# A change to a kernel

A Trainium2 kernel in raw Bass. Each change is traced through the code before it is run; then its result is given, and at the end why.

## The inputs

From the reference program:

~~~python
kernel_name = 'mk_dlrm_tower_d1_rec_r8_466c62'
~~~

The reference program's inputs, by name, type and shape:

~~~text
dense_ctx: float32 [512, 16]
ids: int32 [512, 32]
tbl_0: float32 [125000, 64]
tbl_1: float32 [125000, 64]
tbl_2: float32 [125000, 64]
tbl_3: float32 [1000, 64]
tbl_4: float32 [12500, 64]
tbl_5: float32 [12500, 64]
tbl_6: float32 [1250, 64]
tbl_7: float32 [12500, 64]
tbl_8: float32 [1250, 64]
tbl_9: float32 [1000, 64]
tbl_10: float32 [1000, 64]
tbl_11: float32 [1000, 64]
tbl_12: float32 [12500, 64]
tbl_13: float32 [1250, 64]
tbl_14: float32 [1250, 64]
tbl_15: float32 [1250, 64]
tbl_16: float32 [1000, 64]
tbl_17: float32 [12500, 64]
tbl_18: float32 [12500, 64]
tbl_19: float32 [12500, 64]
tbl_20: float32 [1250, 64]
tbl_21: float32 [1250, 64]
tbl_22: float32 [1250, 64]
tbl_23: float32 [1250, 64]
tbl_24: float32 [1000, 64]
tbl_25: float32 [1250, 64]
tbl_26: float32 [1250, 64]
tbl_27: float32 [1000, 64]
tbl_28: float32 [1000, 64]
tbl_29: float32 [1250, 64]
tbl_30: float32 [1250, 64]
tbl_31: float32 [1250, 64]
W_top1: float32 [208, 512]
b_top1: float32 [512]
W_top2: float32 [512, 256]
b_top2: float32 [256]
W_top3: float32 [256, 1]
L0_rec_w0: float32 [128, 1024]
L0_rec_b0: float32 [128]
L0_rec_w1: float32 [128, 2048]
L0_rec_b1: float32 [128]
~~~

## The kernel

This version passes the check below.

~~~python
from contextlib import ExitStack
import concourse.bass as bass
from concourse import mybir
import numpy as np
F32 = mybir.dt.float32
F32R = mybir.dt.float32r
I32 = mybir.dt.int32
ALU = mybir.AluOpType
ACT = mybir.ActivationFunctionType
AX_X = mybir.AxisListType.X
P = 128
B, F, D = 512, 32, 64
H = 64
NC = B // P
ND = 4
N = ND * P
G = NC * D // ND
GC = D // ND
T1, T2 = 4, 16
XROWS = 48
BAND = 2 * F + 3
SLOTS = 5
GA = 6
LOADS = 6
P_NAMES = ["P0", "P1"]
Q_NAMES = ["Q%d" % j for j in range(T2 // 2)]
FILLED = Q_NAMES[2:]
LAST = G - 1
MODES = {
    "A": dict(P0="V", P1="F", S="V", Q0="F", Q1="V", Q2="F", Q3="V", Q4="F", Q5="V", Q6="F", Q7="V"),
    "B": dict(P0="V", P1="P", S="V", Q0="P", Q1="V", Q2="P", Q3="P", Q4="V", Q5="P", Q6="F", Q7="P"),
}
V_LAG = 2
LEAD = 3
def mode(g, name):
    return MODES["A" if g < GA else "B"][name]
def pairs(g):
    return (P_NAMES if g < LAST else []) + (Q_NAMES if g >= 0 else [])
def events(kind, g):
    if kind in ("mult", "used"):
        return pairs(g)
    if kind == "hi":
        return [n for n in pairs(g) if mode(g, n) != "F"]
    if kind in ("lo_v", "lo_p"):
        return [n for n in pairs(g) if mode(g, n) == kind[-1].upper()]
    if kind in ("slo_v", "slo_p"):
        return ["S"] if g < LAST and mode(g, "S") == kind[-1].upper() else []
    if kind == "fill":
        return FILLED if g >= 0 else []
    raise ValueError(kind)
def back(g, name, by):
    at, rel = pairs(g).index(name) - by, 0
    while at < 0:
        rel -= 1
        if g + rel < -1:
            return None
        at += len(pairs(g + rel))
    return rel, pairs(g + rel)[at]
def slot(g, name):
    return (sum(len(pairs(i)) for i in range(-1, g)) + pairs(g).index(name)) % SLOTS
class Step:
    def __init__(self, g, reg=None, reg0=0):
        self.g, self.reg, self.reg0 = g, reg, reg0
    def affine(self, value, per):
        return value if self.reg is None else self.reg * (2 * per) + (value - per * self.reg0)
    def count(self, kind, rel=0, name=None):
        g = self.g + rel
        before = sum(len(events(kind, i)) for i in range(-1, g))
        own = events(kind, g)
        value = before + (len(own) if name is None else own.index(name) + 1)
        return self.affine(value, len(events(kind, self.g)))
    def nth(self, rel=0, per=1, off=0):
        return self.affine(per * (self.g + rel + 1) + off, per)
def need(eng, sem, value):
    if not isinstance(value, int) or value > 0:
        eng.wait_ge(sem, value)
def steps(eng, body):
    start, end = GA + 4, LAST - 1
    for g in range(start):
        body(Step(g))
    with eng.Fori(start // 2, end // 2) as turn:
        for u in range(2):
            body(Step(start + u, turn, start))
    for g in range(end, G):
        body(Step(g))
def view(t, offset, dims):
    whole = t[:]
    return bass.AP(tensor=whole.tensor, offset=offset, ap=[list(whole.ap[0])] + [list(d) for d in dims])
def dlrm_tower(nc, dense_ctx, ids, tables, W_top1, b_top1, W_top2, b_top2, W_top3, w0, b0, w1, b1,
               eye, band_const, out):
    with ExitStack() as ctx:
        def sb(name, shape, dt=F32):
            return ctx.enter_context(nc.sbuf_tensor(name, shape, dt))
        def sem(name):
            return ctx.enter_context(nc.semaphore(name))
        emb = sb("emb", [P, F, NC, D])
        idx = sb("idx", [P, NC, F], I32)
        wf = sb("wf", [P, T1 + T2, P])
        wh = sb("wh", [P, T1 + T2, P], F32R)
        wl = sb("wl", [P, T1 + T2, P], F32R)
        wSf = sb("wSf", [P, P])
        wS = sb("wS", [P, P], F32R)
        ident = sb("ident", [P, P])
        bandf = sb("bandf", [P, BAND])
        spread = sb("spread", [P, len(FILLED) * 2, P], F32R)
        bias0 = sb("bias0", [P, 1])
        bias1 = sb("bias1", [P, 1])
        xd = sb("xd", [P, 2, LOADS, N])
        xs = sb("xs", [P, 2, N], F32R)
        xf = sb("xf", [F, N])
        stage = sb("stage", [P, ND, 3, F])
        zf = sb("zf", [P, SLOTS, 2, N])
        zh = sb("zh", [P, SLOTS, 2, N], F32R)
        zl = sb("zl", [P, SLOTS, 2, N], F32R)
        zSf = sb("zSf", [P, N])
        zS = sb("zS", [P, 2, N], F32R)
        hid = sb("hid", [P, 2, N])
        dir1 = sb("dir1", [P, N])
        dir2 = sb("dir2", [P, 2, N])
        acc1 = sb("acc1", [P, NC, N])
        acc2 = sb("acc2", [P, NC, N])
        wt1a = sb("wt1a", [P, B])
        wt1b = sb("wt1b", [P, B])
        wt1c = sb("wt1c", [16, B])
        wt2 = sb("wt2", [P, 4, 256])
        wt3 = sb("wt3", [P, 2])
        bt1 = sb("bt1", [P, 4])
        bt2 = sb("bt2", [P, 2])
        dense = sb("dense", [P, NC, 16])
        denseT = sb("denseT", [16, B])
        xd_flat = xd[:].rearrange("p a t n -> p (a t n)")
        w0_twice = xd_flat[:, 0:2048]
        w0_ext = xd_flat[:, 2048:4096]
        w1_nat = xd_flat[:, 4096:6144]
        zf_flat = zf[:].rearrange("p a t n -> p (a t n)")
        w1_ext = zf_flat[:, 0:4096]
        sym = zf_flat[:, 4096:4096 + 512]
        sym16 = zf_flat[:, 4608:4608 + 128]
        acc2_flat = acc2[:].rearrange("p c n -> p (c n)")
        w1_rot = acc2_flat
        zsum1, zsum2 = zf_flat[:, 0:512], zf_flat[:, 512:1024]
        act1 = zf_flat[:, 1024:3072].rearrange("p (m n) -> p m n", m=4)
        act2 = zf_flat[:, 3072:4096].rearrange("p (m n) -> p m n", m=2)
        yrow = zf_flat[0:1, 4096:4608]
        px = ctx.enter_context(nc.psum_tensor("px", [P, 4, N], F32))
        py1 = ctx.enter_context(nc.psum_tensor("py1", [P, N], F32))
        py2 = ctx.enter_context(nc.psum_tensor("py2", [P, N], F32))
        pt = ctx.enter_context(nc.psum_tensor("pt", [P, ND, P], F32))
        pw = ctx.enter_context(nc.psum_tensor("pw", [P, N], F32))
        x_dram = nc.dram_tensor("x_dram", [2, XROWS, N], F32, kind="Internal").ap()
        ids_in = sem("ids_in")
        consts_in = sem("consts_in")
        cin_in = sem("cin_in")
        top_in = sem("top_in")
        gathered = [sem("gathered%d" % c) for c in range(NC)]
        zeroed = sem("zeroed")
        w_doubled = sem("w_doubled")
        w_turned = sem("w_turned")
        w_high = sem("w_high")
        w_low = sem("w_low")
        s_low = sem("s_low")
        stage_hi = sem("stage_hi")
        stage_lo = sem("stage_lo")
        turned = sem("turned")
        xf_ready = sem("xf_ready")
        xs_ready = sem("xs_ready")
        x_stored = sem("x_stored")
        x_loaded = [sem("x_loaded0"), sem("x_loaded1")]
        mult = sem("mult")
        hi = sem("hi")
        lo_v = sem("lo_v")
        lo_p = sem("lo_p")
        used = sem("used")
        fill = sem("fill")
        s_mult = sem("s_mult")
        s_hi = sem("s_hi")
        slo_v = sem("slo_v")
        slo_p = sem("slo_p")
        y1_ready = sem("y1_ready")
        hid_ready = sem("hid_ready")
        dir1_ready = sem("dir1_ready")
        dir2_ready = sem("dir2_ready")
        acc1_v, acc1_p = sem("acc1_v"), sem("acc1_p")
        acc2_v, acc2_p = sem("acc2_v"), sem("acc2_p")
        zsum_ready = sem("zsum_ready")
        dense_turned, dense_ready = sem("dense_turned"), sem("dense_ready")
        top_mm, top_act = sem("top_mm"), sem("top_act")
        y_ready, y_out = sem("y_ready"), sem("y_out")
        lo_sem = {"V": lo_v, "P": lo_p}
        lo_kind = {"V": "lo_v", "P": "lo_p"}
        def need_low(eng, st, rel, name):
            m = mode(st.g + rel, name)
            need(eng, lo_sem[m], st.count(lo_kind[m], rel, name))
        def need_s_low(eng, st, rel):
            if st.g + rel < -1:
                return
            if mode(st.g + rel, "S") == "V":
                need(eng, slo_v, st.count("slo_v", rel))
            else:
                need(eng, slo_p, st.count("slo_p", rel))
        def pair_tiles(name):
            t = 2 * int(name[1])
            return (t, t) if name[0] == "P" else (T1 + t, t)
        def need_acc1(eng, st, rel):
            if st.g + rel < GA:
                need(eng, acc1_v, st.nth(rel))
            else:
                need(eng, acc1_p, st.nth(rel, off=-GA))
        def need_acc2(eng, st, rel):
            if st.g + rel < GA:
                need(eng, acc2_v, st.nth(rel))
            else:
                need(eng, acc2_p, st.nth(rel, off=-GA))
        def chunk_sum(acc, st, rel):
            if st.reg is None:
                return acc[:, (st.g + rel) // GC, :]
            return acc[:, bass.ds(st.nth(rel - 1) // GC, 1), :].rearrange("p a n -> p (a n)")
        def add_dir2(eng, done, st, rel):
            eng.wait_ge(dir2_ready, st.nth(rel))
            s = chunk_sum(acc2, st, rel)
            if st.g + rel > 0:
                need_acc2(eng, st, rel - 1)
            eng.tensor_tensor(s, s, dir2[:, (st.g + rel) % 2, :], ALU.add).then_inc(done, 1)
        def add_dir1(eng, done, st):
            eng.wait_ge(dir1_ready, st.nth(1))
            s = chunk_sum(acc1, st, 0)
            if st.g > 0:
                need_acc1(eng, st, -1)
            eng.tensor_tensor(s, s, dir1[:], ALU.add).then_inc(done, 2)
        block = ctx.enter_context(nc.Block())
        @block.sync
        def _(sp):
            sp.dma_start(idx[:], ids.rearrange("(c p) f -> p c f", p=P)).then_inc(ids_in, 16)
            sp.dma_start(ident[:], eye).then_inc(consts_in, 16)
            sp.dma_start(bandf[:], band_const).then_inc(consts_in, 16)
            sp.dma_start(w0_twice[:, 0:1024], w0).then_inc(cin_in, 16)
            sp.dma_start(w0_twice[:, 1024:2048], w0).then_inc(cin_in, 16)
            sp.dma_start(w1_nat, w1).then_inc(cin_in, 16)
            sp.dma_start(bias0[:], b0.rearrange("(p a) -> p a", a=1)).then_inc(consts_in, 16)
            sp.dma_start(bias1[:], b1.rearrange("(p a) -> p a", a=1)).then_inc(consts_in, 16)
            for half in range(2):
                sp.dma_start(wt1a[H * half:H * half + H, :], W_top1[0:H, :]).then_inc(top_in, 16)
            sp.dma_start(wt1b[:], W_top1[H:H + P, :]).then_inc(top_in, 16)
            sp.dma_start(wt1c[:], W_top1[H + P:H + P + 16, :]).then_inc(top_in, 16)
            sp.dma_start(wt2[:], W_top2.rearrange("(k p) n -> p k n", p=P)).then_inc(top_in, 16)
            sp.dma_start(wt3[:], W_top3.rearrange("(k p) n -> p (k n)", p=P), allow_slow_non_contiguous=True).then_inc(top_in, 16)
            sp.dma_start(bt1[:], b_top1.rearrange("(k p) -> p k", p=P), allow_slow_non_contiguous=True).then_inc(top_in, 16)
            sp.dma_start(bt2[:], b_top2.rearrange("(k p) -> p k", p=P), allow_slow_non_contiguous=True).then_inc(top_in, 16)
            sp.dma_start(dense[:], dense_ctx.rearrange("(c p) n -> p c n", p=P)).then_inc(top_in, 16)
            def load_x(st, rel):
                s = (st.g + rel) % 2
                sp.wait_ge(xf_ready, st.nth(rel))
                sp.dma_start(x_dram[s, 0:F, :], xf[:]).then_inc(x_stored, 16)
                sp.dma_start(x_dram[s, F:XROWS, :], xf[0:XROWS - F, :]).then_inc(x_stored, 16)
                sp.wait_ge(x_stored, st.nth(rel, 32))
                src = x_dram[s]
                def rows(r, dj):
                    return bass.AP(tensor=src.tensor, offset=src.offset + r * N, ap=[[dj * N, 4], [N, F], [1, N]])
                tiles = [(4, rows(0, 0)), (5, rows(16, 0))] + [(t, rows(4 * t, 1)) for t in range(T1)]
                for t, ap in tiles:
                    sp.dma_start(xd[:, s, t, :], ap).then_inc(x_loaded[s], 16)
            sp.wait_ge(w_turned, 6)
            load_x(Step(0), 0)
            load_x(Step(1), 0)
            def step(st):
                if st.g + 2 < G:
                    load_x(st, 2)
            steps(sp, step)
            sp.wait_ge(y_ready, 1)
            sp.dma_start(out.rearrange("b a -> a b"), yrow).then_inc(y_out, 16)
            sp.wait_ge(y_out, 16)
        @block.gpsimd
        def _(pool):
            pool.wait_ge(ids_in, 16)
            for c in range(NC):
                for f in range(F):
                    pool.indirect_dma_start(
                        out=emb[:, f, c, :], out_offset=None, in_=tables[f],
                        in_offset=bass.IndirectOffsetOnAxis(ap=idx[:, c, f:f + 1], axis=0),
                    ).then_inc(gathered[c], 16)
            def low(st, rel, name):
                if mode(st.g + rel, name) != "P":
                    return
                s = slot(st.g + rel, name)
                pool.wait_ge(hi, st.count("hi", rel, name))
                pool.tensor_tensor(zl[:, s], zf[:, s], zh[:, s].bitcast(F32), ALU.subtract).then_inc(lo_p, 1)
            def step(st):
                if st.g < GA:
                    return
                for name in pairs(st.g):
                    low(st, 0, name)
                    if name == "P1" and mode(st.g, "S") == "P":
                        pool.wait_ge(s_hi, st.nth(1))
                        s = (st.g + 1) % 2
                        pool.tensor_tensor(zS[H:P, s], zSf[H:P], zS[H:P, s].bitcast(F32),
                                           ALU.subtract).then_inc(slo_p, 1)
                    if name == "Q2" and st.g > GA:
                        add_dir2(pool, acc2_p, st, -1)
                    if name == "Q6" and st.g % 2 == 0 and st.g < LAST:
                        add_dir1(pool, acc1_p, st)
            pool.wait_ge(acc1_v, GA)
            pool.wait_ge(acc2_v, GA)
            steps(pool, step)
            add_dir2(pool, acc2_p, Step(LAST), 0)
        @block.scalar
        def _(act):
            banks = [px[:, 0], px[:, 1], px[:, 2], px[:, 3], pw[:]]
            for b in range(5):
                act.wait_ge(w_turned, b + 1)
                dst = slice(4 * b, 4 * b + 4)
                act.activation(wh[:, dst].rearrange("p t n -> p (t n)"), banks[b], ACT.Copy).then_inc(w_high, 1)
                act.activation(wf[:, dst].rearrange("p t n -> p (t n)"), banks[b], ACT.Copy).then_inc(w_high, 1)
            act.wait_ge(w_turned, 6)
            act.activation(wS[:], pt[:, 0, :], ACT.Copy).then_inc(w_high, 1)
            act.activation(wSf[:], pt[:, 0, :], ACT.Copy).then_inc(w_high, 1)
            act.wait_ge(consts_in, 64)
            act.wait_ge(zeroed, 1)
            def stage_x(st, rel):
                if st.g + rel >= 1:
                    act.wait_ge(turned, st.nth(rel - 1))
                cols = emb[:].rearrange("p f c d -> p f (c d)")[:, :, bass.ds(st.nth(rel - 1, ND), ND)].rearrange("p f d -> p d f")
                act.activation(stage[:, :, 2, :], cols, ACT.Copy).then_inc(stage_hi, 1)
                act.activation(stage[:, :, 0, :].bitcast(F32R), cols, ACT.Copy).then_inc(stage_hi, 1)
            def copy_xf(st, rel):
                act.wait_ge(turned, st.nth(rel))
                if st.g + rel >= 1:
                    act.wait_ge(x_stored, st.nth(rel - 1, 32))
                act.activation(xf[:], pt[2 * F:3 * F].rearrange("p a n -> p (a n)"), ACT.Copy).then_inc(xf_ready, 1)
            def copy_xs(st, rel):
                if st.g + rel >= 2:
                    act.wait_ge(fill, st.count("fill", rel - 2))
                act.activation(xs[0:2 * F, (st.g + rel) % 2], pt[0:2 * F].rearrange("p a n -> p (a n)"),
                               ACT.Copy).then_inc(xs_ready, 1)
            def high(st, name):
                if mode(st.g, name) == "F":
                    return
                s = slot(st.g, name)
                act.wait_ge(mult, st.count("mult", 0, name))
                prev = back(st.g, name, SLOTS)
                if prev is not None:
                    act.wait_ge(used, st.count("used", *prev))
                act.activation(zh[:, s], zf[:, s], ACT.Copy).then_inc(hi, 1)
            def high_s(st):
                act.wait_ge(s_mult, st.nth(1))
                if st.g >= 1:
                    act.wait_ge(y1_ready, st.nth(-1))
                act.activation(zS[:, (st.g + 1) % 2], zSf[:], ACT.Copy).then_inc(s_hi, 1)
            def finish_1(st):
                s = (st.g + 1) % 2
                act.wait_ge(y1_ready, st.nth(1))
                if st.g >= 1:
                    act.wait_ge(mult, st.count("mult", -1, "Q7"))
                act.activation(hid[0:H, s], py1[0:H], ACT.Relu, bias=bias0[0:H]).then_inc(hid_ready, 1)
                act.activation(hid[H:P, s], py1[0:H], ACT.Relu, bias=bias0[0:H]).then_inc(hid_ready, 1)
                if s == 0 and st.g >= 1:
                    need_acc1(act, st, 0)
                act.activation(dir1[H * s:H * s + H], py1[H:P], ACT.Relu, bias=bias0[H:P]).then_inc(dir1_ready, 1)
            def finish_2(st, rel):
                act.wait_ge(used, st.count("used", rel, "Q7"))
                if st.g + rel >= 2:
                    need_acc2(act, st, rel - 2)
                act.activation(dir2[:, (st.g + rel) % 2], py2[:], ACT.Relu, bias=bias1[:]).then_inc(dir2_ready, 1)
            act.wait_ge(gathered[0], 16 * F)
            act.wait_ge(s_low, 3)
            for k in range(2):
                stage_x(Step(k), 0)
                copy_xf(Step(k), 0)
                copy_xs(Step(k), 0)
            start = Step(-1)
            for name in P_NAMES:
                high(start, name)
            high_s(start)
            finish_1(start)
            def step(st):
                if st.g == GA:
                    for c in range(1, NC):
                        act.wait_ge(gathered[c], 16 * F)
                for name in pairs(st.g):
                    high(st, name)
                    if name == "P1":
                        high_s(st)
                        if st.g + 2 < G:
                            stage_x(st, 2)
                    if name == "Q1" and st.g >= 1:
                        finish_2(st, -1)
                    if name == "Q4" and st.g < LAST:
                        finish_1(st)
                    if name == "Q6" and st.g + 2 < G:
                        copy_xf(st, 2)
                    if name == "Q7" and st.g + 2 < G:
                        copy_xs(st, 2)
            steps(act, step)
            finish_2(Step(LAST), 0)
            for m in range(4):
                act.wait_ge(top_mm, m + 1)
                act.activation(act1[:, m], px[:, m], ACT.Relu, bias=bt1[:, m:m + 1]).then_inc(top_act, 1)
            for m in range(2):
                act.wait_ge(top_mm, 4 + m + 1)
                act.activation(act2[:, m], (py1, py2)[m][:], ACT.Relu, bias=bt2[:, m:m + 1]).then_inc(top_act, 1)
            act.wait_ge(top_mm, 7)
            act.activation(yrow, pw[0:1, :], ACT.Copy).then_inc(y_ready, 1)
        @block.vector
        def _(dve):
            dve.memset(xs[2 * F:P].bitcast(F32), 0.0).then_inc(zeroed, 1)
            dve.memset(acc1[:], 0.0).then_inc(zeroed, 1)
            dve.wait_ge(cin_in, 48)
            dve.tensor_copy(w0_ext.rearrange("p (h a f) -> p h a f", a=2, f=F),
                            w0_twice[:, 0:1024].rearrange("p (h a f) -> p h a f", a=1, f=F)
                            .to_broadcast([P, F, 2, F])).then_inc(w_doubled, 1)
            dve.tensor_copy(w1_ext.rearrange("p (h a f) -> p h a f", a=2, f=F),
                            w1_nat.rearrange("p (h a f) -> p h a f", a=1, f=F)
                            .to_broadcast([P, H, 2, F])).then_inc(w_doubled, 1)
            dve.wait_ge(w_doubled, 2)
            straight = view(xd, 2048, [[1, 16], [2 * F + 1, F]])
            crossed = view(xd, 0, [[F, 16], [F + 1, F]])
            dve.tensor_tensor(sym.rearrange("p (r i) -> p r i", i=F), straight, crossed, ALU.add).then_inc(w_doubled, 1)
            dve.wait_ge(w_doubled, 3)
            dve.tensor_copy(sym[:, 0:F], view(xd, 2048, [[2 * F + 1, F]])).then_inc(w_doubled, 1)
            dve.tensor_copy(sym16.rearrange("p (j i) -> p j i", i=F),
                            view(xd, 2048 + 16, [[0, 4], [2 * F + 1, F]])).then_inc(w_doubled, 1)
            for odd in range(2):
                dve.tensor_copy(w1_rot[:, 1024 * odd:1024 * odd + 1024].rearrange("p (s u i) -> p s u i", u=2, i=F),
                                view(zf, odd, [[2, 16], [2 * F * F + 1, 2], [2 * F + 1, F]])).then_inc(w_doubled, 1)
            dve.wait_ge(consts_in, 64)
            t = 2 * int(FILLED[0][1])
            for dst, n, rot in ((0, 8 - t, 4 * t), (8 - t, 8, 1)):
                dve.tensor_copy(spread[:, dst:dst + n].rearrange("p t (j i) -> p t j i", i=F),
                                view(bandf, rot, [[4, n], [1, 4], [1, F]])).then_inc(w_doubled, 1)
            for b in range(5):
                dst = slice(4 * b, 4 * b + 4)
                dve.wait_ge(w_high, 2 * b + 2)
                dve.tensor_tensor(wl[:, dst], wf[:, dst], wh[:, dst].bitcast(F32), ALU.subtract).then_inc(w_low, 1)
            dve.wait_ge(w_high, 12)
            dve.tensor_tensor(wS[32:64], wSf[32:64], wS[32:64].bitcast(F32), ALU.subtract).then_inc(s_low, 1)
            dve.tensor_tensor(wS[96:128], wSf[96:128], wS[96:128].bitcast(F32), ALU.subtract).then_inc(s_low, 1)
            dve.wait_ge(top_in, 16 * 9)
            dve.wait_ge(s_low, 2)
            dve.wait_ge(dense_turned, 1)
            dve.tensor_copy(denseT[:], pt[0:16].rearrange("p a n -> p (a n)")).then_inc(s_low, 1)
            def stage_low(st, rel):
                dve.wait_ge(stage_hi, st.nth(rel, 2))
                dve.tensor_tensor(stage[:, :, 1, :], stage[:, :, 2, :], stage[:, :, 0, :],
                                  ALU.subtract).then_inc(stage_lo, 1)
            def slot_free(st, name):
                prev = back(st.g, name, SLOTS)
                if prev is None:
                    return
                if mode(st.g + prev[0], prev[1]) == "F":
                    dve.wait_ge(used, st.count("used", *prev))
                else:
                    need_low(dve, st, *prev)
            def products(st, name):
                s = slot(st.g, name)
                _, t = pair_tiles(name)
                slot_free(st, name)
                if name[0] == "P":
                    x = (st.g + 1) % 2
                    if name == "P0":
                        dve.wait_ge(x_loaded[x], st.nth(1, 8 * LOADS, 8 * LOADS * (1 - x)))
                    left, right = xd[:, x, t:t + 2, :], xd[:, x, 4:5, :]
                else:
                    if name == "Q0":
                        dve.wait_ge(hid_ready, st.nth(0, 2))
                    if name in FILLED:
                        dve.wait_ge(fill, st.count("fill", 0, name))
                        left = px[:, t % 4:t % 4 + 2, :]
                    else:
                        left = xd[:, st.g % 2, t:t + 2, :]
                    right = hid[:, st.g % 2:st.g % 2 + 1, :]
                dve.tensor_tensor(zf[:, s], left, right.to_broadcast([P, 2, N]), ALU.mult).then_inc(mult, 1)
            def products_s(st):
                x = (st.g + 1) % 2
                need_s_low(dve, st, -1)
                dve.tensor_tensor(zSf[:], xd[:, x, 5, :], xd[:, x, 4, :], ALU.mult).then_inc(s_mult, 1)
            def low(st, rel, name):
                if mode(st.g + rel, name) != "V":
                    return
                s = slot(st.g + rel, name)
                dve.wait_ge(hi, st.count("hi", rel, name))
                dve.tensor_tensor(zl[:, s], zf[:, s], zh[:, s].bitcast(F32), ALU.subtract).then_inc(lo_v, 1)
            def low_s(st):
                if mode(st.g, "S") == "V":
                    s = (st.g + 1) % 2
                    dve.wait_ge(s_hi, st.nth(1))
                    dve.tensor_tensor(zS[H:P, s], zSf[H:P], zS[H:P, s].bitcast(F32), ALU.subtract).then_inc(slo_v, 1)
            stage_low(Step(0), 0)
            stage_low(Step(1), 0)
            dve.wait_ge(w_turned, 6)
            dve.memset(acc2[:], 0.0).then_inc(zeroed, 1)
            dve.wait_ge(zeroed, 3)
            start = Step(-1)
            products(start, "P0")
            products(start, "P1")
            products_s(start)
            low_s(start)
            def step(st):
                for name in pairs(st.g):
                    products(st, name)
                    if name == "P1":
                        products_s(st)
                    behind = back(st.g, name, V_LAG)
                    if behind is not None:
                        low(st, *behind)
                    if name == "Q0" and st.g < LAST:
                        low_s(st)
                    if name == "Q1" and st.g + 2 < G:
                        stage_low(st, 2)
                    if name == "Q2" and 1 <= st.g <= GA:
                        add_dir2(dve, acc2_v, st, -1)
                    if name == "Q6" and st.g % 2 == 0 and st.g < GA:
                        add_dir1(dve, acc1_v, st)
            steps(dve, step)
            for name in pairs(LAST)[-V_LAG:]:
                low(Step(LAST), 0, name)
            dve.wait_ge(used, Step(LAST).count("used"))
            dve.wait_ge(acc1_p, G - GA)
            dve.tensor_reduce(zsum1.rearrange("p (c b) -> p c b", b=P),
                              acc1[:].rearrange("p c (d b) -> p c b d", d=ND), AX_X, ALU.add).then_inc(zsum_ready, 1)
            dve.wait_ge(acc2_p, G - GA)
            dve.tensor_reduce(zsum2.rearrange("p (c b) -> p c b", b=P),
                              acc2[:].rearrange("p c (d b) -> p c b d", d=ND), AX_X, ALU.add).then_inc(zsum_ready, 1)
        @block.tensor
        def _(pe):
            pe.wait_ge(consts_in, 64)
            pe.wait_ge(w_doubled, 9)
            banks = [px[:, 0], px[:, 1], px[:, 2], px[:, 3], pw[:]]
            for t in range(T1 + T2):
                src = sym[:, P * t:P * t + P] if t < T1 else w1_rot[:, P * (t - T1):P * (t - T1) + P]
                tr = pe.transpose(banks[t // 4][:, P * (t % 4):P * (t % 4) + P], src, ident[:])
                if t % 4 == 3:
                    tr.then_inc(w_turned, 1)
            pe.transpose(pt[:, 0, :], sym16, ident[:]).then_inc(w_turned, 1)
            pe.wait_ge(top_in, 16 * 9)
            pe.wait_ge(s_low, 2)
            for c in range(NC):
                tr = pe.transpose(pt[0:16, c, :], dense[:, c, :], ident[:])
            tr.then_inc(dense_turned, 1)
            def turn_x(st, rel):
                pe.wait_ge(stage_lo, st.nth(rel))
                if st.g + rel >= 1:
                    pe.wait_ge(xs_ready, st.nth(rel - 1))
                for d in range(ND):
                    tr = pe.transpose(pt[0:3 * F, d, :], stage[:, d].rearrange("p a f -> p (a f)"), ident[:])
                tr.then_inc(turned, 1)
            def fill_x(st, name):
                _, t = pair_tiles(name)
                if name == FILLED[0]:
                    pe.wait_ge(xs_ready, st.nth(0))
                if name in FILLED[:2]:
                    if st.g >= 1:
                        pe.wait_ge(mult, st.count("mult", -1, FILLED[FILLED.index(name) - 2]))
                else:
                    pe.wait_ge(mult, st.count("mult", 0, FILLED[FILLED.index(name) - 2]))
                for h in range(2):
                    mm = pe.matmul(px[:, (t + h) % 4, :], spread[:, t + h - 2 * int(FILLED[0][1])], xs[:, st.g % 2],
                                   start=True, stop=True)
                mm.then_inc(fill, 1)
            def layer(st, name):
                s = slot(st.g, name)
                w, _ = pair_tiles(name)
                bank = py1 if name[0] == "P" else py2
                first, last = name in ("P0", "Q0"), name == "Q7"
                if name == "P0" and st.g >= 0:
                    pe.wait_ge(dir1_ready, st.nth(0))
                if name == "Q0" and st.g >= 1:
                    pe.wait_ge(dir2_ready, st.nth(-1))
                if mode(st.g, name) == "F":
                    pe.wait_ge(mult, st.count("mult", 0, name))
                    for h in range(2):
                        mm = pe.matmul(bank[:], wf[:, w + h], zf[:, s, h], start=first and h == 0, stop=last and h == 1)
                else:
                    pe.wait_ge(hi, st.count("hi", 0, name))
                    for h in range(2):
                        pe.matmul(bank[:], wh[:, w + h], zh[:, s, h], start=first and h == 0, stop=False)
                        pe.matmul(bank[:], wl[:, w + h], zh[:, s, h], start=False, stop=False)
                    need_low(pe, st, 0, name)
                    for h in range(2):
                        mm = pe.matmul(bank[:], wh[:, w + h], zl[:, s, h], start=False, stop=last and h == 1)
                mm.then_inc(used, 1)
            def layer_s(st):
                need_s_low(pe, st, 0)
                pe.matmul(py1[:], wS[:], zS[:, (st.g + 1) % 2], start=False, stop=True).then_inc(y1_ready, 1)
            pe.wait_ge(zeroed, 2)
            pe.wait_ge(s_low, 3)
            turn_x(Step(0), 0)
            pe.wait_ge(xf_ready, 1)
            turn_x(Step(1), 0)
            pe.wait_ge(w_low, 5)
            start = Step(-1)
            layer(start, "P0")
            layer(start, "P1")
            layer_s(start)
            def step(st):
                names = pairs(st.g)
                order = (P_NAMES + Q_NAMES)
                for name in order:
                    at = order.index(name) + LEAD
                    if name == "P0":
                        for early in order[:at + 1]:
                            if early in FILLED:
                                fill_x(st, early)
                    elif at < len(order) and order[at] in FILLED:
                        fill_x(st, order[at])
                    if name in names:
                        layer(st, name)
                    if name == "P1" and st.g < LAST:
                        layer_s(st)
                    if name == "Q1" and st.g + 2 < G:
                        turn_x(st, 2)
            steps(pe, step)
            pe.wait_ge(zsum_ready, 2)
            for m in range(4):
                cols = slice(P * m, P * m + P)
                pe.matmul(px[:, m], wt1a[:, cols], zsum1, start=True, stop=False)
                pe.matmul(px[:, m], wt1b[:, cols], zsum2, start=False, stop=False)
                pe.matmul(px[:, m], wt1c[:, cols], denseT[:], start=False, stop=True).then_inc(top_mm, 1)
            for m in range(2):
                for k in range(4):
                    if m == 0:
                        pe.wait_ge(top_act, k + 1)
                    mm = pe.matmul((py1, py2)[m][:], wt2[:, k, P * m:P * m + P], act1[:, k], start=k == 0, stop=k == 3)
                mm.then_inc(top_mm, 1)
            for k in range(2):
                pe.wait_ge(top_act, 4 + k + 1)
                mm = pe.matmul(pw[0:1, :], wt3[:, k:k + 1], act2[:, k], start=k == 0, stop=k == 1)
            mm.then_inc(top_mm, 1)
_SMALL = ["W_top1", "b_top1", "W_top2", "b_top2", "W_top3", "L0_rec_w0", "L0_rec_b0", "L0_rec_w1", "L0_rec_b1"]
_INS = ["dense_ctx", "ids"] + ["tbl_%d" % f for f in range(F)] + _SMALL
def kernel(**inputs):
    import concourse.bacc as _bacc
    from concourse.bass_utils import run_bass_kernel_spmd as _run
    nc = _bacc.Bacc("TRN2", target_bir_lowering=False, num_devices=1)
    arrays, args = {}, {}
    given = {name: np.ascontiguousarray(inputs[name]) for name in _INS}
    given["eye"] = np.eye(P, dtype=np.float32)
    row, col = np.arange(P)[:, None], np.arange(BAND)[None, :]
    given["band"] = ((row < 2 * F) & (row % F == col % F)).astype(np.float32)
    for name, a in given.items():
        arrays["in_" + name] = a
        args[name] = nc.dram_tensor("in_" + name, a.shape, mybir.dt.from_np(a.dtype), kind="ExternalInput").ap()
    out = nc.dram_tensor("out_0", (B, 1), F32, kind="ExternalOutput").ap()
    dlrm_tower(nc, args["dense_ctx"], args["ids"], [args["tbl_%d" % f] for f in range(F)],
               *[args[name] for name in _SMALL], args["eye"], args["band"], out)
    r = _run(nc, [arrays], core_ids=[0])
    return r.results[0]["out_0"]
~~~

## The check

Each version is built for the chip and then run in the instruction-level simulator with its race detector on. The run must end, and the outputs must be finite and agree with the reference within bounds. A version can fail by a data race, a semaphore race, a deadlock, NaN or inf, wrong values, a read of memory that it has not written, or a refusal by the build. The simulator fills memory that was never written with NaN and refuses most reads of bytes that still belong to an earlier tile.

## Change 1, to the kernel above

~~~diff
--- before.py
+++ after.py
@@ -31,6 +31,7 @@
     "B": dict(P0="V", P1="P", S="V", Q0="P", Q1="V", Q2="P", Q3="P", Q4="V", Q5="P", Q6="F", Q7="P"),
 }
 V_LAG = 2
+XF_AFTER, TURN_AFTER = "Q5", "Q1"
 LEAD = 3
 def mode(g, name):
     return MODES["A" if g < GA else "B"][name]
@@ -75,7 +76,7 @@
     if not isinstance(value, int) or value > 0:
         eng.wait_ge(sem, value)
 def steps(eng, body):
-    start, end = GA + 4, LAST - 1
+    start, end = GA + 4, LAST - 3
     for g in range(start):
         body(Step(g))
     with eng.Fori(start // 2, end // 2) as turn:
@@ -145,8 +146,8 @@
         px = ctx.enter_context(nc.psum_tensor("px", [P, 4, N], F32))
         py1 = ctx.enter_context(nc.psum_tensor("py1", [P, N], F32))
         py2 = ctx.enter_context(nc.psum_tensor("py2", [P, N], F32))
-        pt = ctx.enter_context(nc.psum_tensor("pt", [P, ND, P], F32))
-        pw = ctx.enter_context(nc.psum_tensor("pw", [P, N], F32))
+        pt = ctx.enter_context(nc.psum_tensor("pt", [P, 2, ND, P], F32))
+        pw = pt[:, 1].rearrange("p a n -> p (a n)")
         x_dram = nc.dram_tensor("x_dram", [2, XROWS, N], F32, kind="Internal").ap()
         ids_in = sem("ids_in")
         consts_in = sem("consts_in")
@@ -247,24 +248,35 @@
             sp.dma_start(bt1[:], b_top1.rearrange("(k p) -> p k", p=P), allow_slow_non_contiguous=True).then_inc(top_in, 16)
             sp.dma_start(bt2[:], b_top2.rearrange("(k p) -> p k", p=P), allow_slow_non_contiguous=True).then_inc(top_in, 16)
             sp.dma_start(dense[:], dense_ctx.rearrange("(c p) n -> p c n", p=P)).then_inc(top_in, 16)
-            def load_x(st, rel):
+            def store_x(st, rel):
                 s = (st.g + rel) % 2
                 sp.wait_ge(xf_ready, st.nth(rel))
                 sp.dma_start(x_dram[s, 0:F, :], xf[:]).then_inc(x_stored, 16)
                 sp.dma_start(x_dram[s, F:XROWS, :], xf[0:XROWS - F, :]).then_inc(x_stored, 16)
-                sp.wait_ge(x_stored, st.nth(rel, 32))
+            def load_x(st, rel):
+                s = (st.g + rel) % 2
                 src = x_dram[s]
                 def rows(r, dj):
                     return bass.AP(tensor=src.tensor, offset=src.offset + r * N, ap=[[dj * N, 4], [N, F], [1, N]])
-                tiles = [(4, rows(0, 0)), (5, rows(16, 0))] + [(t, rows(4 * t, 1)) for t in range(T1)]
-                for t, ap in tiles:
-                    sp.dma_start(xd[:, s, t, :], ap).then_inc(x_loaded[s], 16)
+                if st.g + rel == 2:
+                    sp.wait_ge(s_mult, 1)
+                sp.wait_ge(x_stored, st.nth(rel, 32))
+                sp.dma_start(xd[:, s, 4, :], rows(0, 0)).then_inc(x_loaded[s], 16)
+                sp.dma_start(xd[:, s, 5, :], rows(16, 0)).then_inc(x_loaded[s], 16)
+                if st.g + rel >= 2:
+                    sp.wait_ge(mult, st.count("mult", rel - 2, "Q1"))
+                for t in range(T1):
+                    sp.dma_start(xd[:, s, t, :], rows(4 * t, 1)).then_inc(x_loaded[s], 16)
             sp.wait_ge(w_turned, 6)
-            load_x(Step(0), 0)
-            load_x(Step(1), 0)
+            for k in range(3):
+                store_x(Step(k), 0)
+                if k < 2:
+                    load_x(Step(k), 0)
             def step(st):
                 if st.g + 2 < G:
                     load_x(st, 2)
+                if st.g + 3 < G:
+                    store_x(st, 3)
             steps(sp, step)
             sp.wait_ge(y_ready, 1)
             sp.dma_start(out.rearrange("b a -> a b"), yrow).then_inc(y_out, 16)
@@ -304,15 +316,15 @@
             add_dir2(pool, acc2_p, Step(LAST), 0)
         @block.scalar
         def _(act):
-            banks = [px[:, 0], px[:, 1], px[:, 2], px[:, 3], pw[:]]
+            banks = [px[:, 0], px[:, 1], px[:, 2], px[:, 3], pw]
             for b in range(5):
                 act.wait_ge(w_turned, b + 1)
                 dst = slice(4 * b, 4 * b + 4)
                 act.activation(wh[:, dst].rearrange("p t n -> p (t n)"), banks[b], ACT.Copy).then_inc(w_high, 1)
                 act.activation(wf[:, dst].rearrange("p t n -> p (t n)"), banks[b], ACT.Copy).then_inc(w_high, 1)
             act.wait_ge(w_turned, 6)
-            act.activation(wS[:], pt[:, 0, :], ACT.Copy).then_inc(w_high, 1)
-            act.activation(wSf[:], pt[:, 0, :], ACT.Copy).then_inc(w_high, 1)
+            act.activation(wS[:], pt[:, 0, 0], ACT.Copy).then_inc(w_high, 1)
+            act.activation(wSf[:], pt[:, 0, 0], ACT.Copy).then_inc(w_high, 1)
             act.wait_ge(consts_in, 64)
             act.wait_ge(zeroed, 1)
             def stage_x(st, rel):
@@ -325,11 +337,11 @@
                 act.wait_ge(turned, st.nth(rel))
                 if st.g + rel >= 1:
                     act.wait_ge(x_stored, st.nth(rel - 1, 32))
-                act.activation(xf[:], pt[2 * F:3 * F].rearrange("p a n -> p (a n)"), ACT.Copy).then_inc(xf_ready, 1)
+                act.activation(xf[:], pt[2 * F:3 * F, (st.g + rel) % 2].rearrange("p a n -> p (a n)"), ACT.Copy).then_inc(xf_ready, 1)
             def copy_xs(st, rel):
                 if st.g + rel >= 2:
                     act.wait_ge(fill, st.count("fill", rel - 2))
-                act.activation(xs[0:2 * F, (st.g + rel) % 2], pt[0:2 * F].rearrange("p a n -> p (a n)"),
+                act.activation(xs[0:2 * F, (st.g + rel) % 2], pt[0:2 * F, (st.g + rel) % 2].rearrange("p a n -> p (a n)"),
                                ACT.Copy).then_inc(xs_ready, 1)
             def high(st, name):
                 if mode(st.g, name) == "F":
@@ -362,10 +374,11 @@
                 act.activation(dir2[:, (st.g + rel) % 2], py2[:], ACT.Relu, bias=bias1[:]).then_inc(dir2_ready, 1)
             act.wait_ge(gathered[0], 16 * F)
             act.wait_ge(s_low, 3)
-            for k in range(2):
+            for k in range(3):
                 stage_x(Step(k), 0)
                 copy_xf(Step(k), 0)
-                copy_xs(Step(k), 0)
+                if k < 2:
+                    copy_xs(Step(k), 0)
             start = Step(-1)
             for name in P_NAMES:
                 high(start, name)
@@ -375,18 +388,18 @@
                 if st.g == GA:
                     for c in range(1, NC):
                         act.wait_ge(gathered[c], 16 * F)
+                if st.g + 3 < G:
+                    stage_x(st, 3)
                 for name in pairs(st.g):
                     high(st, name)
                     if name == "P1":
                         high_s(st)
-                        if st.g + 2 < G:
-                            stage_x(st, 2)
                     if name == "Q1" and st.g >= 1:
                         finish_2(st, -1)
                     if name == "Q4" and st.g < LAST:
                         finish_1(st)
-                    if name == "Q6" and st.g + 2 < G:
-                        copy_xf(st, 2)
+                    if name == XF_AFTER and st.g + 3 < G:
+                        copy_xf(st, 3)
                     if name == "Q7" and st.g + 2 < G:
                         copy_xs(st, 2)
             steps(act, step)
@@ -398,7 +411,7 @@
                 act.wait_ge(top_mm, 4 + m + 1)
                 act.activation(act2[:, m], (py1, py2)[m][:], ACT.Relu, bias=bt2[:, m:m + 1]).then_inc(top_act, 1)
             act.wait_ge(top_mm, 7)
-            act.activation(yrow, pw[0:1, :], ACT.Copy).then_inc(y_ready, 1)
+            act.activation(yrow, pw[0:1], ACT.Copy).then_inc(y_ready, 1)
         @block.vector
         def _(dve):
             dve.memset(xs[2 * F:P].bitcast(F32), 0.0).then_inc(zeroed, 1)
@@ -436,7 +449,7 @@
             dve.wait_ge(top_in, 16 * 9)
             dve.wait_ge(s_low, 2)
             dve.wait_ge(dense_turned, 1)
-            dve.tensor_copy(denseT[:], pt[0:16].rearrange("p a n -> p (a n)")).then_inc(s_low, 1)
+            dve.tensor_copy(denseT[:], pt[0:16, 0].rearrange("p a n -> p (a n)")).then_inc(s_low, 1)
             def stage_low(st, rel):
                 dve.wait_ge(stage_hi, st.nth(rel, 2))
                 dve.tensor_tensor(stage[:, :, 1, :], stage[:, :, 2, :], stage[:, :, 0, :],
@@ -483,8 +496,8 @@
                     s = (st.g + 1) % 2
                     dve.wait_ge(s_hi, st.nth(1))
                     dve.tensor_tensor(zS[H:P, s], zSf[H:P], zS[H:P, s].bitcast(F32), ALU.subtract).then_inc(slo_v, 1)
-            stage_low(Step(0), 0)
-            stage_low(Step(1), 0)
+            for k in range(3):
+                stage_low(Step(k), 0)
             dve.wait_ge(w_turned, 6)
             dve.memset(acc2[:], 0.0).then_inc(zeroed, 1)
             dve.wait_ge(zeroed, 3)
@@ -503,8 +516,8 @@
                         low(st, *behind)
                     if name == "Q0" and st.g < LAST:
                         low_s(st)
-                    if name == "Q1" and st.g + 2 < G:
-                        stage_low(st, 2)
+                    if name == "Q0" and st.g + 3 < G:
+                        stage_low(st, 3)
                     if name == "Q2" and 1 <= st.g <= GA:
                         add_dir2(dve, acc2_v, st, -1)
                     if name == "Q6" and st.g % 2 == 0 and st.g < GA:
@@ -523,24 +536,24 @@
         def _(pe):
             pe.wait_ge(consts_in, 64)
             pe.wait_ge(w_doubled, 9)
-            banks = [px[:, 0], px[:, 1], px[:, 2], px[:, 3], pw[:]]
+            banks = [px[:, 0], px[:, 1], px[:, 2], px[:, 3], pw]
             for t in range(T1 + T2):
                 src = sym[:, P * t:P * t + P] if t < T1 else w1_rot[:, P * (t - T1):P * (t - T1) + P]
                 tr = pe.transpose(banks[t // 4][:, P * (t % 4):P * (t % 4) + P], src, ident[:])
                 if t % 4 == 3:
                     tr.then_inc(w_turned, 1)
-            pe.transpose(pt[:, 0, :], sym16, ident[:]).then_inc(w_turned, 1)
+            pe.transpose(pt[:, 0, 0], sym16, ident[:]).then_inc(w_turned, 1)
             pe.wait_ge(top_in, 16 * 9)
             pe.wait_ge(s_low, 2)
             for c in range(NC):
-                tr = pe.transpose(pt[0:16, c, :], dense[:, c, :], ident[:])
+                tr = pe.transpose(pt[0:16, 0, c], dense[:, c, :], ident[:])
             tr.then_inc(dense_turned, 1)
             def turn_x(st, rel):
                 pe.wait_ge(stage_lo, st.nth(rel))
-                if st.g + rel >= 1:
-                    pe.wait_ge(xs_ready, st.nth(rel - 1))
+                if st.g + rel >= 2:
+                    pe.wait_ge(xs_ready, st.nth(rel - 2))
                 for d in range(ND):
-                    tr = pe.transpose(pt[0:3 * F, d, :], stage[:, d].rearrange("p a f -> p (a f)"), ident[:])
+                    tr = pe.transpose(pt[0:3 * F, (st.g + rel) % 2, d], stage[:, d].rearrange("p a f -> p (a f)"), ident[:])
                 tr.then_inc(turned, 1)
             def fill_x(st, name):
                 _, t = pair_tiles(name)
@@ -582,10 +595,9 @@
                 pe.matmul(py1[:], wS[:], zS[:, (st.g + 1) % 2], start=False, stop=True).then_inc(y1_ready, 1)
             pe.wait_ge(zeroed, 2)
             pe.wait_ge(s_low, 3)
-            turn_x(Step(0), 0)
-            pe.wait_ge(xf_ready, 1)
-            turn_x(Step(1), 0)
             pe.wait_ge(w_low, 5)
+            for k in range(3):
+                turn_x(Step(k), 0)
             start = Step(-1)
             layer(start, "P0")
             layer(start, "P1")
@@ -605,8 +617,8 @@
                         layer(st, name)
                     if name == "P1" and st.g < LAST:
                         layer_s(st)
-                    if name == "Q1" and st.g + 2 < G:
-                        turn_x(st, 2)
+                    if name == TURN_AFTER and st.g + 3 < G:
+                        turn_x(st, 3)
             steps(pe, step)
             pe.wait_ge(zsum_ready, 2)
             for m in range(4):
@@ -622,7 +634,7 @@
                 mm.then_inc(top_mm, 1)
             for k in range(2):
                 pe.wait_ge(top_act, 4 + k + 1)
-                mm = pe.matmul(pw[0:1, :], wt3[:, k:k + 1], act2[:, k], start=k == 0, stop=k == 1)
+                mm = pe.matmul(pw[0:1], wt3[:, k:k + 1], act2[:, k], start=k == 0, stop=k == 1)
             mm.then_inc(top_mm, 1)
 _SMALL = ["W_top1", "b_top1", "W_top2", "b_top2", "W_top3", "L0_rec_w0", "L0_rec_b0", "L0_rec_w1", "L0_rec_b1"]
 _INS = ["dense_ctx", "ids"] + ["tbl_%d" % f for f in range(F)] + _SMALL
~~~

### Trace

1. The diff in order.
 - New constants `XF_AFTER = "Q5"` and `TURN_AFTER = "Q1"`.
 - Loop `end` goes from `LAST - 1` to `LAST - 3`.
 - `pt` becomes [P, 2, 4, 128], and `pw` becomes a view of `pt[:, 1]`.
 - `load_x` is split into `store_x` (writes `x_dram`, increments `x_stored`) and `load_x` (writes `xd`, increments `x_loaded`), with new waits on `s_mult` and `mult`. Stores run three steps ahead.
 - ACT: `stage_x` and `copy_xf` run three ahead with three prologue trips; `copy_xs` stays two ahead; the `pt` half is chosen by parity.
 - DVE: `stage_low` runs three ahead, at Q0; the denseT source is respelled.
 - PE: respelled `pt` and `pw` operands, `turn_x` three ahead waiting `xs_ready` at rel-2, `w_low` wait moved before the turns, `xf_ready` wait removed.

2. Loop bounds. G = 64, LAST = 63, start = 10, end = 60. `Fori(5, 30)` covers g = 10..59, then 60..63 are unrolled. In the loop the largest prefetch is 59+3 = 62; g = 60 reaches 63; g = 61 is stopped by `st.g + 3 < G`. Column offset `nth(2, 4)` at turn 5, u = 0 is 40 + 52 - 40 = 52 = 4*13, and at 63 it is 252..255. Even `start` keeps the parity `(st.g + rel) % 2` true on every turn. The bounds hold.

3. PSUM. px takes 4 banks, py1 and py2 one each, pt 512*2*4 bytes = two banks: eight in all, the capacity the Trainium skill's PSUM page gives. Each `pt[.., h, d]` output stays in one bank, and `pw[0:1]` keeps [1, 512]. ACT and DVE reads of PSUM and PE writes to it are legal.

4. Does `turn_x(1)` overwrite weights in bank `pt[:, 1]` before ACT copies them? PE now has `pe.wait_ge(w_low, 5)` before the turns. The fifth `wl` subtraction waits `w_high` 10, after both reads of `banks[4]`. For half 0, `s_low` 3 follows the denseT copy and `w_high` 12. Closed by the moved wait.

5. Reuse of the `pt` halves. `turn_x(2)` writes half 0 after `xs_ready` 1, and `copy_xf(0)` precedes `copy_xs(0)` on ACT, a strict FIFO queue. At g = 20, `turn_x(23)` writes half 1 after `xs_ready` 22 (x 21 copied at step 19); `copy_xf(21)` was at step 18. ACT may still read x 22 in half 0, another bank. At the end x 63 sits in half 1 and is read at steps 60 and 61, long before the `pw` matmul behind `zsum_ready` and `top_act`. `copy_xs(g+2)` has no `turned` wait of its own, but `copy_xf(g+2)` on ACT waited one step earlier. No collision.

6. `stage`. At step g ACT waits `turned` g+3 (x g+2), which PE gives at step g-1 after Q1; for g = 0 it is 3, from the prologue. DVE `stage_low(g+3)` waits `stage_hi` 2(g+4), and PE waits `stage_lo` g+4. DVE's `low_s` just before already needs `high_s`, later on ACT than `stage_x`. No cycle arises. The gathered chunks 1..3 are awaited at g = 6, while chunk 1 is first staged at g = 13.

7. `xf` and `x_stored`. `copy_xf(2)` waits `x_stored` 64, both stores of x 0 and x 1. At g = 20, `copy_xf(23)` waits 32*23 = 736, and store 23 cannot issue before `xf_ready` 24. SP waits 32*23 for load 22 before it issues store 23, so no later increments can fill either count.

8. `xd`. Tiles 4 and 5 of slot 0 are overwritten by load 2. P0, P1 and S of step -1 read them, and `sp.wait_ge(s_mult, 1)` follows them. For load 22 the chain is `x_stored` from `xf_ready` 23, after ACT's high Q5 at step 19, which waits `mult` behind DVE's S product. Tiles 0..3 are also read by Q0 and Q1 of step g; `mult` count(0, "Q1") covers those. DVE waits 96 per load on each `x_loaded`, and the next same-parity load starts after that wait. Closed.

9. `x_dram` in steady state. Store g+3 writes slot (g+1)%2, from which load g+1 reads. At g = 20, store 23 waits `xf_ready` 24; ACT issued that copy after high Q5 of step 20, whose `mult` comes after DVE's P0 wait for all six loads of x 21. The reads are finished, so this half is ordered.

10. `x_dram` in the prologue. SP's stream is store 0, load 0, store 1, load 1, store 2. Load 0 is six DMAs reading rows 0..47 of `x_dram[0]`, with increments on `x_loaded[0]`. Store 2 has s = 0 and writes rows 0..47 of `x_dram[0]`. What puts load 0's completion before it? Store 2 waits only `xf_ready` 3. ACT's third `copy_xf` waits `turned` 3 and `x_stored` 64. PE's `turn_x(2)` waits `stage_lo` 3 and `xs_ready` 1. `stage_low(2)` waits `stage_hi` 6, and `stage_x(2)` waits `turned` 2. None of them observes `x_loaded[0]`; its first waiter is DVE's P0 of step -1, and ACT's first `high` that depends on it comes after the prologue loop. The before version issued store 2 behind Q6 of step 0, where that chain existed.

11. Could the shared SP queue close it? `x_stored` 64 means the stores of x 1, issued after load 0, have completed. The Trainium skill's DMA page says that within one queue of one engine a later completion shows an earlier descriptor has finished reading. That argues stale reads are unlikely on the chip: 32- and 16-row stores can use all 16 engines, load 0 a subset. The same page tells authors that the ordering available is the completion semaphore, and that placement on one queue is not a substitute. By semaphores, load 0's reads and store 2's writes of the same DRAM bytes stay unordered, and the values may still come out right.

12. Weighing. The PSUM sharing, stage chain and `xd` slots all have closing waits, and no deadlock was found. The remaining fault is store 2 against load 0 in `x_dram[0]`, present in the prologue on every schedule as a missing semaphore edge. The forecast is a reported data race; the doubt is whether the detector credits the read order inside one DMA queue. If it does, the version passes, with this access as the riskiest and the `x_stored` 64 wait as the line that covers it.

Verdict before the run: it fails with a data race (chance of passing: 40 in 100).

### Result

The version passed the check.

## Why change 1 passed

A near version failed with a data race:

~~~text
RaceCondition: Single-core race (core 0)
WRITE(xd) without proper synchronization with prior op READ(xd) which is DVE instruction #25, but this WRITE is only synchronized with DVE instructions through #22. The current op is SDMA packets on HWDGE queue of SP (qSPDynamicHW) engines 0,1,2,3 (#35 on engine 0).
Prior Instruction I-1728 : DVE TensorTensor out=[dt.float32@zf_set+1024:[[5120, 128], [1, 1024]]] in=[dt.float32@xd_set+1024:[[6144, 128], [1, 1024]], dt.float32@xd_set+2048:[[6144, 128], [0, 2], [1, 512]]] op=AluOpType.mult  update:S[mult]++1
[cut]
~~~

From that version to this one:

~~~diff
--- before.py
+++ after.py
@@ -259,4 +259,6 @@
                 def rows(r, dj):
                     return bass.AP(tensor=src.tensor, offset=src.offset + r * N, ap=[[dj * N, 4], [N, F], [1, N]])
+                if st.g + rel == 2:
+                    sp.wait_ge(s_mult, 1)
                 sp.wait_ge(x_stored, st.nth(rel, 32))
                 sp.dma_start(xd[:, s, 4, :], rows(0, 0)).then_inc(x_loaded[s], 16)
~~~

The riskiest place is `load_x` for x 2, which overwrites `xd` slot 0 while step -1 may still be using it. P0 and P1 of step -1 read tile 4, and S reads tiles 5 and 4.

Without the added lines, SP waits only for `x_stored` 96. That leads back through `xf_ready` 3, `turned` 3 and `stage_low(2)`, all prologue work that does not wait for P1. The near version's message shows this: its unsynchronised READ has inputs at `xd_set+1024` and `xd_set+2048` (tiles 2 and 3 with tile 4, slot 0) and updates `mult`, which is P1. The WRITE runs on engines 0 to 3; it is likely the tile 4 load.

`if st.g + rel == 2:` with `sp.wait_ge(s_mult, 1)` closes it. DVE issues `products_s` after P0 and P1, and the Trainium skill's PSUM page calls its queue strict FIFO, so the first `s_mult` increment follows all three readers. Tiles 0 to 3 have their own wait on `mult` through Q1.

Later loads need no such line. For x 22, `x_stored` 736 depends on the `copy_xf` after `high` of Q5 at step 19, and that Q5 product follows S. The rule is that every reader must be ordered before the overwrite; it comes from the message.

On a chip. No chip run of this version is shown, and a pass in the simulator leaves that open.

The trace in hindsight. Steps 10 to 12 went wrong, on store 2 against load 0 in `x_dram[0]`. Step 10 says "Store 2 waits only `xf_ready` 3", but on SP `load_x(Step(1), 0)` has already executed `sp.wait_ge(x_stored, st.nth(rel, 32))` with value 64.

Step 11 noticed that this proves the stores of x 1 complete, then dismissed it with "not a substitute". That warning concerns a DMA that reads what an earlier DMA wrote, with no wait. Here a semaphore is awaited. The Trainium skill's DMA page gives the lowest-numbered k engines on HWDGE: load 0, with outer dimension 4, likely uses engines 0 to 3, as the near version's write does. The stores of 32 and 16 rows likely use all 16. Their increments land after every earlier read in the same queue of the same engine, so 64 covers load 0's reads too. Computing k from the printed shapes would have shown this.

Step 8 correctly closed the `xd` hazard with the `s_mult` wait.

To carry over. When loads and stores are prefetched further ahead, trace the first overwrite of each slot back to every prologue reader. Before calling two DMAs on one HWDGE queue unordered, work out their engine sets and what an awaited later completion on those engines already proves.
